# A change to a kernel

A Trainium2 kernel in raw Bass. Each change is traced through the code before it is run; then its result is given, and at the end why.

## The inputs

From the reference program:

~~~python
kernel_name = 'mk_xattn_ffn_d1_seqx_r8_16c7c4'
~~~

The reference program's inputs, by name, type and shape:

~~~text
x: float32 [4, 256, 256]
ctx_1024: float32 [4, 256, 128]
L0_xattn_in_proj_w: float32 [256, 128]
L0_xattn_conv_w: float32 [256, 1, 4]
L0_xattn_conv_b: float32 [256]
L0_xattn_x_proj_w: float32 [40, 256]
L0_xattn_dt_proj_w: float32 [256, 8]
L0_xattn_dt_proj_b: float32 [256]
L0_xattn_A_log: float32 [256, 16]
L0_xattn_D: float32 [256]
L0_ffn_gate_w: float32 [256, 16]
L0_ffn_expert_bias: float32 [16]
L0_ffn_shared_gate_w: float32 [256, 128]
L0_ffn_shared_up_w: float32 [256, 128]
L0_ffn_shared_down_w: float32 [128, 256]
L0_ffn_experts_gate_up: float32 [16, 256, 256]
L0_ffn_experts_down: float32 [16, 128, 256]
~~~

## The kernel

This version passes the check below. Parts that the changes do not touch are left out, as marked.

~~~python
from contextlib import ExitStack
import concourse.bass as bass
from concourse import mybir
import numpy as np
ALU = mybir.AluOpType
ACT = mybir.ActivationFunctionType
F32 = mybir.dt.float32
BF16 = mybir.dt.bfloat16
U32 = mybir.dt.uint32
AX_X = mybir.AxisListType.X
P = 128
LN2 = 0.6931471805599453
ATANH = (2.0000000012778267, 0.6666639578183403, 0.4002308285536912, 0.27970779753899433, 0.2818452560443701)
C4 = ATANH[4]
FACTORS = [(-r.real, r.imag ** 2) for r in np.roots(ATANH[::-1]) if r.imag > 0]
def block_kernel(nc, x, ctxT_in, inwT_in, taps_in, small_in, gu_in, dn_in, out):
    B, L, H = x.shape
    DM = ctxT_in.shape[0]
    K = taps_in.shape[1]
    E = gu_in.shape[1] - 1
    F = dn_in.shape[0]
    DI, NS, R = 256, 16, 8
    HB = DI // P
    LB = L // P
    NT = B * LB
    BH = 2
    TH = B // BH
    C = BH * L
    NBC = 2 * NS
    NPROJ = 3 * NBC + R
    TOPK = 2
    NJ = E + (TOPK * NT * P - E) // P
    SMALL = small_in.shape[1]
    assert C == 512 and DM == P and F == P and HB == 2 and LB == 2 and H == HB * P and NBC == 32
    EPS = 1e-5
    RING = 12
    BEHIND = 10
    HEAD = (6, 2)
    PE_HEAD = 6
    POOL_HEAD = (8, 2)
    WARM = (14, 12, 16, 9, 4, 6, 4, 5, 2)
    with ExitStack() as stack:
        def sb(name, shape, dt=F32):
            return stack.enter_context(nc.sbuf_tensor(name, shape, dt))
        def sem(name):
            return stack.enter_context(nc.semaphore(name))
        bank = [stack.enter_context(nc.psum_tensor(f"bank{i}", [P, 512], F32)) for i in range(8)]
# ... lines 48 to 51 left out
        x_sb = sb("x_sb", [P, B, LB, H])
        gu_sb = sb("gu_sb", [P, E + 1, HB, 2 * F])
        dn_sb = sb("dn_sb", [P, E + 1, H])
        def view(at, *dims):
            n = int(np.prod(dims))
            v = small[:, at:at + n]
            return v if len(dims) == 1 else v.rearrange(f"p (a b) -> p a b", a=dims[0])
# ... lines 59 to 64 left out
        ident = sb("ident", [P, P])
# ... lines 66 to 79 left out
        st6 = sb("st6", [P, NT, 6])
        mv = sb("mv", [P, NT, 2])
        ve = sb("ve", [P, NT])
        rstd = sb("rstd", [P, NT])
# ... lines 84 to 88 left out
        hc = products[:, 1]
        yz = du_sb
        xh = soft["abs"][:].rearrange("p a h c -> p (a h c)").rearrange("p (t d) -> p t d", t=NT)
        xhT = soft["relu"][:].rearrange("p a h c -> p (a h c)").rearrange("p (k t q) -> p k t q", k=HB, t=NT)
        o_sb = soft["t"][:].rearrange("p a h c -> p (a h c)").rearrange("p (t d) -> p t d", t=NT)
        picked = [soft["s"], soft["v"]]
        rows = scan_in[:].rearrange("p a c -> p (a c)")[:, 0:NJ * H].rearrange("p (j d) -> p j d", j=NJ)
        xh_dram = nc.dram_tensor("xh_dram", [NT * P, H], F32).ap()
        YROWS = (1 + TOPK) * NT * P
        y_dram = nc.dram_tensor("y_dram", [YROWS + NJ * P, H], F32).ap()
# ... lines 99 to 104 left out
        both = sb("both", [P, NT, E], BF16)
# ... lines 106 to 110 left out
        before = sb("before", [P, P], BF16)
# ... lines 112 to 175 left out
        dtu_ready = sem("dtu_ready")
        bn = sem("bn")
        var_ready = sem("var_ready")
        rstd_ready = sem("rstd_ready")
# ... lines 180 to 191 left out
        summed = sem("summed")
        yz_ready = sem("yz_ready")
        yz_T = sem("yz_T")
        x1_ready = sem("x1_ready")
        xh_ready = [sem(f"xh_ready{i}") for i in range(TH)]
        xh_out = sem("xh_out")
        consts_e = sem("consts_e")
# ... lines 199 to 241 left out
        decay_ps = [[bank[6], bank[7]], [bank[4], bank[5]]]
        yT_ps = [bank[6], bank[7], bank[2], bank[3]]
        xhT_ps = [[bank[4], bank[5]], [bank[6], bank[7]]]
        logit_ps = [bank[0], bank[1]]
        NTH = NT // TH
        def picked_rows(k):
            return picked[k][:].rearrange("p a h c -> p (a h c)").rearrange("p (t d) -> p t d", t=NT)
        def fetch_choice(engine, k):
            engine.wait_ge(y_out, 16 * NJ)
            for b in range(B):
                at = (1 + k) * NT * P + b * L
                engine.dma_start(picked_rows(k)[:, b * LB:(b + 1) * LB, :],
                                 y_dram[at:at + L, :].rearrange("(t p) d -> p t d", p=P)).then_inc((picked_first, picked_second)[k][b], 16)
        def act_stage(th, i, h):
            return th * 6 * HB + (HB * i + h + 1 if i < 2 else 2 * HB + 4 * h + i - 1)
        def dve_stage(th, i, h):
            return th * 4 * HB + (h + 1 if i == 0 else HB + 3 * h + i)
        block = stack.enter_context(nc.Block())
        @block.sync
        def _(sp):
            sp.dma_start(ctxT[:], ctxT_in).then_inc(in_first, 16)
            sp.dma_start(cw_rep[:], taps_in.partition_broadcast(P)).then_inc(in_taps, 16)
            sp.dma_start(x_sb[:], x.rearrange("b (t p) d -> p b t d", p=P)).then_inc(in_x, 16)
            sp.dma_start(gu_sb[:], gu_in).then_inc(in_ffn, 16)
            sp.dma_start(dn_sb[:], dn_in).then_inc(in_ffn, 16)
            for th in range(TH):
                sp.wait_ge(xh_ready[th], NTH)
                sp.dma_start(xh_dram[th * NTH * P:(th + 1) * NTH * P, :].rearrange("(t p) d -> p t d", p=P),
                             xh[:, th * NTH:(th + 1) * NTH, :]).then_inc(xh_out, 16)
            fetch_choice(sp, 0)
            for b in range(B):
                sp.wait_ge(o_ready, b + 1)
                sp.dma_start(out[b].rearrange("(t p) d -> p t d", p=P), o_sb[:, b * LB:(b + 1) * LB, :]).then_inc(out_done, 16)
            sp.wait_ge(out_done, 16 * B)
        @block.gpsimd
        def _(pool):
            nc.gpsimd.memset(ident[:], 0.0).then_inc(ident_zeroed, 1)
            nc.gpsimd.memset(minus_half[:], -0.5).then_inc(consts, 1)
            for i, c in enumerate((float(np.log(C4)), FACTORS[0][0], FACTORS[1][0])):
                nc.gpsimd.memset(soft_c[:, i:i + 1], c).then_inc(soft_consts, 1)
            pool.wait_ge(ident_zeroed, 1)
            nc.gpsimd.affine_select(out=ident[:], in_=ident[:], compare_op=ALU.not_equal, fill=1.0, base=0,
                                    pattern=[[-1, P]], channel_multiplier=1).then_inc(ident_ready, 1)
            nc.gpsimd.iota(expert_no[:], [[1, E]], base=0, channel_multiplier=0,
                           allow_small_or_imprecise_dtypes=True).then_inc(consts, 1)
            nc.gpsimd.iota(count_up[:], [[1, P]], base=0, channel_multiplier=0,
                           allow_small_or_imprecise_dtypes=True).then_inc(consts_e, 1)
            nc.gpsimd.iota(block_no[:], [[P, NT]], base=0, channel_multiplier=0,
                           allow_small_or_imprecise_dtypes=True).then_inc(consts_e, 1)
            nc.gpsimd.iota(row_no[:], [[0, 1]], base=0, channel_multiplier=1,
                           allow_small_or_imprecise_dtypes=True).then_inc(consts_e, 1)
            nc.gpsimd.iota(block_t[:], [[NT, TOPK], [1, NT]], base=NT, channel_multiplier=0,
                           allow_small_or_imprecise_dtypes=True).then_inc(consts_e, 1)
            nc.gpsimd.iota(spare_row[:], [[P, 32]], base=YROWS, channel_multiplier=1,
                           allow_small_or_imprecise_dtypes=True).then_inc(consts_e, 1)
            nc.gpsimd.memset(zeros_e[:], 0.0).then_inc(consts_e, 1)
            nc.gpsimd.memset(ones[:], 1.0).then_inc(consts_e, 1)
# ... lines 299 to 302 left out
            pool.wait_ge(var_ready, 1)
            nc.gpsimd.tensor_tensor(rstd[:], ve[:], minus_half[:], ALU.pow).then_inc(rstd_ready, 1)
            pool.wait_ge(in_small, 16)
            for k in range(TH * HB):
                th, h = divmod(k, HB)
                pool.wait_ge(u_ready, k + 1)
                nc.gpsimd.tensor_scalar(du_sb[:, th, h, :], u_sb[:, th, h, :], d_sb[:, h:h + 1], 1.0,
                                        ALU.mult, ALU.mult).then_inc(du_ready, 1)
            def step_input(th):
                for h in range(HB):
                    pool.wait_ge(soft_dve, dve_stage(th, 3, h))
                    nc.gpsimd.tensor_tensor(dtu_sb[:, th, h, :], dt_sb[:, th, h, :], u_sb[:, th, h, :],
                                            ALU.mult).then_inc(dtu_ready, 1)
            def drive(th, j, q):
                pool.wait_ge(brep_copied, j + 1)
                for h in range(HB):
                    if not (isinstance(j, int) and j < 2):
                        pool.wait_ge(scanned, HB * j - 2 * HB + h + 1)
                    nc.gpsimd.tensor_tensor(dbu[:, q, h, :], dtu_sb[:, th, h, :], brep[:, q, :],
                                            ALU.mult).then_inc(dbu_ready, 1)
            step_input(0)
            for th in range(TH):
                pool.wait_ge(dtu_ready, (th + 1) * HB)
                for n in range(POOL_HEAD[th]):
# ... lines 327 to 329 left out
                with pool.Fori(POOL_HEAD[th] // 2, NS // 2) as m:
                    for q in range(2):
                        drive(th, m * 2 + (th * NS + q), q)
            for th in range(TH):
                pool.wait_ge(var_ready, th + 2)
                ts = slice(th * NTH, (th + 1) * NTH)
                nc.gpsimd.tensor_tensor(rstd[:, ts], ve[:, ts], minus_half[:, ts], ALU.pow).then_inc(rstd_ready, 1)
            tk = token_of.rearrange("p k t c j -> p (k t) c j")
            b1 = block1.rearrange("p k t j -> p (k t) j")
            pool.wait_ge(block1_ready, 1)
            nc.gpsimd.tensor_scalar(tk[:, :, 0, :], b1, row_no[:, 0:1], 1.0, ALU.mult, ALU.mult).then_inc(token_of_ready, 1)
            nc.gpsimd.tensor_tensor(tk[:, :, 1, :], b1, block_t[:].rearrange("p k t -> p (k t)").unsqueeze(2)
                                    .to_broadcast([P, TOPK * NT, 32]), ALU.mult).then_inc(token_of_ready, 1)
            pool.wait_ge(xh_out, 16 * TH)
            pool.wait_ge(tokens_ready, 1)
            for j in range(NJ + BEHIND):
# ... lines 346 to 358 left out
        def _(act):
# ... lines 360 to 362 left out
            def make_u(k):
                th, h = divmod(k, HB)
                act.wait_ge(conv_done, k + 1)
                nc.scalar.activation(u_sb[:, th, h, :], conv_ps[k][:], ACT.Silu,
                                     bias=cb_sb[:, h:h + 1]).then_inc(u_ready, 1)
            def make_z(b):
                for h in range(HB):
                    t = b * HB + h
                    nc.scalar.activation(zs_sb[:, b // BH, h, (b % BH) * L:(b % BH + 1) * L], x_sb[:, b, h, :],
                                         ACT.Silu, bias=nmr[:, t:t + 1], scale=rstd[:, t:t + 1]).then_inc(z_ready, 1)
            act.wait_ge(in_small, 16)
            make_u(0)
# ... lines 375 to 384 left out
            def absolute(th):
                for h in range(HB):
                    act.wait_ge(dtp_done, HB * th + h + 1)
                    nc.scalar.activation(soft["abs"][:, th, h, :], dtp_ps[th * HB + h][:], ACT.Abs,
                                         bias=db_sb[:, h:h + 1]).then_inc(abs_ready, 1)
            def first_exps(th):
                for h in range(HB):
                    act.wait_ge(abs_ready, HB * th + h + 1)
                    nc.scalar.activation(soft["s"][:, th, h, :], soft["abs"][:, th, h, :], ACT.Exp,
                                         scale=-1.0).then_inc(soft_act, 1)
                for h in range(HB):
                    act.wait_ge(soft_act, act_stage(th, 0, h))
                    nc.scalar.activation(soft["t"][:, th, h, :], soft["s"][:, th, h, :], ACT.Ln,
                                         bias=1.0, scale=0.5).then_inc(soft_act, 1)
            def second_exps(th, h):
                w = {n: v[:, th, h, :] for n, v in soft.items()}
                act.wait_ge(soft_dve, dve_stage(th, 0, h))
                nc.scalar.activation(w["s"], w["v"], ACT.Exp, scale=-1.0, bias=soft_c[:, 0:1]).then_inc(soft_act, 1)
                act.wait_ge(soft_act, act_stage(th, 2, h))
                nc.scalar.activation(w["t"], w["s"], ACT.Square, scale=1.0 / C4).then_inc(soft_act, 1)
                act.wait_ge(soft_act, act_stage(th, 3, h))
                nc.scalar.activation(w["abs"], w["t"], ACT.Square, bias=soft_c[:, 1:2]).then_inc(soft_act, 1)
                nc.scalar.activation(w["v"], w["t"], ACT.Square, bias=soft_c[:, 2:3]).then_inc(soft_act, 1)
# ... lines 408 to 413 left out
            def decay(th, n, j, q):
                first = isinstance(j, int) and j < 2
                act.wait_ge(brep_made, j + 1)
                if not first:
                    act.wait_ge(dbu_ready, HB * j - HB)
                nc.scalar.copy(brep[:, q, :], b_ps[:]).then_inc(brep_copied, 1)
                if first:
                    act.wait_ge(decay_zeroed, HB * (q + 1))
                for h in range(HB):
                    if not first:
                        act.wait_ge(scanned, HB * j - 2 * HB + h + 1)
                    elif j == 0:
                        act.wait_ge(soft_dve, dve_stage(0, 3, h))
                    v = decay_ps[q][h][:].rearrange("p (b l) -> p b l", b=BH)[:, :, 1:]
                    d = dt_sb[:, th, h, :].rearrange("p (b l) -> p b l", b=BH)[:, :, 1:]
                    nc.scalar.activation(v, d, ACT.Exp, scale=A_sb[:, h, bass.ds(n, 1)]).then_inc(decay_ready, 1)
            act.wait_ge(a_ready, 1)
            for th in range(TH):
                if th >= 1:
                    act.wait_ge(soft_dve, dve_stage(th, 3, HB - 1))
                head = HEAD[th]
                for n in range(head):
                    decay(th, n, th * NS + n, n % 2)
                    if th == 0 and n == 1:
                        first_exps(1)
                    if th == 0 and n in (3, 5):
                        second_exps(1, (n - 3) // 2)
                with act.Fori(head // 2, NS // 2) as m:
                    for q in range(2):
                        decay(th, m * 2 + q, m * 2 + (th * NS + q), q)
            nc.scalar.preload_act_table(ACT.Sigmoid)
            def move_xhT(th):
                for k in range(HB):
                    act.wait_ge(xh_T, HB * th + k + 1)
                    nc.scalar.copy(xhT[:, k, th * NTH:(th + 1) * NTH, :].rearrange("p t q -> p (t q)"),
                                   xhT_ps[th][k][:]).then_inc(xh_c, 1)
            def sigmoid(th):
                act.wait_ge(logits, th + 1)
                nc.scalar.activation(score[:, th * NTH:(th + 1) * NTH, :].rearrange("p t e -> p (t e)"),
                                     logit_ps[th][:, 0:NTH * E], ACT.Sigmoid).then_inc(scored, 1)
            act.wait_ge(nmr_ready, 2)
            for t in range(NTH):
                nc.scalar.activation(xh[:, t, :], x_sb[:, t // LB, t % LB, :], ACT.Identity, bias=nmr[:, t:t + 1],
                                     scale=rstd[:, t:t + 1]).then_inc(xh_ready[0], 1)
            move_xhT(0)
            sigmoid(0)
            move_xhT(1)
            sigmoid(1)
            nc.scalar.preload_act_table(ACT.Silu)
            def gate(t):
                act.wait_ge(gu_made, t + 1)
                if t >= 2:
                    act.wait_ge(hm_ready, t - 1)
                nc.scalar.activation(sg[:, t % 2, :], bank[4 + t % 2][:, 0:F], ACT.Silu).then_inc(silu_done, 1)
            def move_hT(t):
                act.wait_ge(h_T, t + 1)
                if t >= 2:
                    act.wait_ge(down_done, t - 1)
                nc.scalar.copy(hT[:, t % 2, :], bank[6 + t % 2][:, 0:P]).then_inc(hT_ready, 1)
            for t in range(NT):
                gate(t)
                if t >= 1:
                    move_hT(t - 1)
            move_hT(NT - 1)
            def expert_gate(j, q):
                act.wait_ge(egu_made, j + 1)
                if not (isinstance(j, int) and j < 2):
                    act.wait_ge(ehm_ready, j - 1)
                nc.scalar.activation(sg[:, q, :], bank[2 + q][:, 0:F], ACT.Silu).then_inc(esilu_done, 1)
            def expert_hT(j, q):
                act.wait_ge(eh_T, j + 1)
                if not (isinstance(j, int) and j < 2):
                    act.wait_ge(edown_done, j - 1)
                nc.scalar.copy(hT[:, q, :], bank[4 + q][:, 0:P]).then_inc(ehT_ready, 1)
            def expert_y(j, q):
                act.wait_ge(edown_done, j + 1)
                nc.scalar.copy(rows[:, bass.ds(j, 1), :].rearrange("p a d -> p (a d)"), bank[6 + q][:, 0:H]).then_inc(y_moved, 1)
            expert_gate(0, 0)
            expert_gate(1, 1)
            expert_hT(0, 0)
            with act.Fori(1, NJ // 2) as m:
                for q in range(2):
                    expert_gate(m * 2 + q, q)
                    expert_hT(m * 2 + (q - 1), 1 - q)
                    expert_y(m * 2 + (q - 2), q)
            expert_gate(NJ - 1, 0)
            expert_hT(NJ - 2, 1)
            expert_y(NJ - 3, 0)
            expert_hT(NJ - 1, 0)
            expert_y(NJ - 2, 1)
            expert_y(NJ - 1, 0)
            fetch_choice(act, 1)
            act.wait_ge(weights_ready, 1)
            for t in range(NT):
                act.wait_ge(picked_second[t // LB], 16)
                nc.scalar.activation(picked_rows(1)[:, t, :], picked_rows(1)[:, t, :], ACT.Copy,
                                     scale=weight[:, 1, t:t + 1]).then_inc(second_weighted, 1)
        @block.vector
        def _(dve):
            dve.wait_ge(in_first, 32)
            dve.wait_ge(in_taps, 16)
            for h in range(HB):
                nc.vector.tensor_tensor(wkT[:, h, :, :], inwT[:, h, :].unsqueeze(1).to_broadcast([P, K, P]),
                                        cw_rep[:, h, :, :], ALU.mult).then_inc(taps_ready, 1)
            bn_count = [0]
            def stats(ts):
                for t in ts:
                    nc.vector.bn_stats(st6[:, t, :], x_sb[:, t // LB, t % LB, :]).then_inc(bn, 1)
                for i, t in enumerate(ts):
                    dve.wait_ge(bn, bn_count[0] + i + 1)
                    nc.vector.bn_aggr(mv[:, t, :], st6[:, t, :]).then_inc(bn, 1)
                bn_count[0] += 2 * len(ts)
                dve.wait_ge(bn, bn_count[0])
                nc.vector.tensor_scalar(ve[:, ts[0]:ts[-1] + 1], mv[:, ts[0]:ts[-1] + 1, 1], EPS, None,
                                        ALU.add).then_inc(var_ready, 1)
            dve.wait_ge(in_x, 16)
            stats(range(NT))
            dve.wait_ge(ident_ready, 1)
            idn = [ident[0:3 * NBC, q * NBC:(q + 1) * NBC] for q in range(3)]
            nc.vector.tensor_tensor(rowsel1[:], idn[0], idn[1], ALU.add).then_inc(rowsel1_ready, 1)
            dve.wait_ge(rowsel1_ready, 1)
            nc.vector.tensor_tensor(rowsel1[:], rowsel1[:], idn[2], ALU.add).then_inc(rowsel1_ready, 1)
            dve.wait_ge(rstd_ready, 1)
            nc.vector.scalar_tensor_tensor(out=nmr[:], in0=mv[:, :, 0], scalar=-1.0, in1=rstd[:],
                                           op0=ALU.mult, op1=ALU.mult).then_inc(nmr_ready, 1)
            dve.wait_ge(rowsel1_ready, 2)
            nc.vector.tensor_copy(rowsel[:], rowsel1[:].unsqueeze(2).to_broadcast([3 * NBC, NBC, P])).then_inc(rowsel_ready, 1)
            def copy_dl(th):
                dve.wait_ge(proj_done, th + 1)
                nc.vector.tensor_copy(dl_sb[3 * NBC:NPROJ, th, :], proj_ps[th][3 * NBC:NPROJ, :]).then_inc(dl_copied, 1)
            def split_bc(th):
                X = proj_ps[th][0:3 * NBC, :]
                c = 5 * th
                nc.vector.tensor_copy(bc3[:, th, :], X).then_inc(split, 1)
                dve.wait_ge(split, c + 1)
# ... lines 549 to 556 left out
            def relu(th):
                for h in range(HB):
                    dve.wait_ge(abs_ready, HB * th + h + 1)
                    nc.vector.tensor_scalar(soft["relu"][:, th, h, :], dtp_ps[th * HB + h][:], db_sb[:, h:h + 1], 0.0,
                                            ALU.add, ALU.max).then_inc(relu_ready, 1)
            def exponents(th):
                for h in range(HB):
                    dve.wait_ge(soft_act, act_stage(th, 1, h))
                    nc.vector.scalar_tensor_tensor(out=soft["v"][:, th, h, :], in0=soft["abs"][:, th, h, :], scalar=LN2,
                                                   in1=soft["t"][:, th, h, :], op0=ALU.add, op1=ALU.add).then_inc(soft_dve, 1)
            def step_size(th, h):
                w = {n: v[:, th, h, :] for n, v in soft.items()}
                dve.wait_ge(soft_act, act_stage(th, 5, h))
                for i, (n, m, (_, d)) in enumerate((("v", "s", FACTORS[1]), ("abs", "v", FACTORS[0]))):
                    nc.vector.scalar_tensor_tensor(out=w["v"], in0=w[n], scalar=d, in1=w[m],
                                                   op0=ALU.add, op1=ALU.mult).then_inc(soft_dve, 1)
                    dve.wait_ge(soft_dve, dve_stage(th, i + 1, h))
                dve.wait_ge(relu_ready, HB * th + h + 1)
                nc.vector.tensor_tensor(dt_sb[:, th, h, :], w["v"], w["relu"], ALU.add).then_inc(soft_dve, 1)
            def zero_decays(q):
                for h in range(HB):
                    nc.vector.memset(decay_ps[q][h][:].rearrange("p (b l) -> p b l", b=BH)[:, :, 0:1],
                                     0.0).then_inc(decay_zeroed, 1)
            copy_dl(0)
            split_bc(0)
            relu(0)
            dve.wait_ge(u_ready, TH * HB)
            zero_decays(0)
            copy_dl(1)
# ... lines 586 to 591 left out
            relu(1)
            dve.wait_ge(relu_ready, HB * TH)
            zero_decays(1)
            def scan(j, q):
# ... lines 596 to 604 left out
                for h in range(HB):
                    dve.wait_ge(scanned, HB * j + h + 1)
                    if not first:
                        dve.wait_ge(summed, HB * j - 2 * HB + h + 1)
                    nc.vector.tensor_tensor(hc[:, q, h, :], hst[:, h, :], c_ps[:], ALU.mult).then_inc(hc_ready, 1)
            def gate_y(th):
                dve.wait_ge(z_ready, NT)
                dve.wait_ge(summed, HB * NS * (th + 1))
                for h in range(HB):
                    nc.vector.tensor_tensor(yz[:, th, h, :], y_ps[h][:], zs_sb[:, th, h, :], ALU.mult).then_inc(yz_ready, 1)
            for th in range(TH):
                scan(th * NS, 0)
                if th >= 1:
                    gate_y(th - 1)
                for n in range(1, HEAD[th]):
                    scan(th * NS + n, n % 2)
                    if th == 0 and n == 1:
                        exponents(1)
                    if th == 0 and n in (3, 5):
                        step_size(1, (n - 3) // 2)
                with dve.Fori(HEAD[th] // 2, NS // 2) as m:
                    for q in range(2):
                        scan(m * 2 + (th * NS + q), q)
            def residual(b):
                dve.wait_ge(yz_T, b + 1)
                xv = x_sb[:, b, :, :]
                nc.vector.tensor_tensor(xv, yT_ps[b][:].rearrange("p (t d) -> p t d", t=LB), xv, ALU.add).then_inc(x1_ready, 1)
            def norm(ts):
                for t in ts:
                    dve.wait_ge(rstd_ready, t // NTH + 2)
                    nc.vector.tensor_scalar(xh[:, t, :], x_sb[:, t // LB, t % LB, :], mv[:, t, 0:1], rstd[:, t:t + 1],
                                            ALU.subtract, ALU.mult).then_inc(xh_ready[1], 1)
            for b in range(BH):
                residual(b)
            dve.wait_ge(x1_ready, BH)
            stats(range(NTH))
            gate_y(TH - 1)
            dve.wait_ge(rstd_ready, 2)
            nc.vector.scalar_tensor_tensor(out=nmr[:, 0:NTH], in0=mv[:, 0:NTH, 0], scalar=-1.0, in1=rstd[:, 0:NTH],
                                           op0=ALU.mult, op1=ALU.mult).then_inc(nmr_ready, 1)
            for b in range(BH, B):
                residual(b)
            dve.wait_ge(x1_ready, B)
            stats(range(NTH, NT))
            norm(range(NTH, NT))
            step = [0]
            def link(ins):
                step[0] += 1
                ins.then_inc(route, 1)
                dve.wait_ge(route, step[0])
            def shared(t):
                dve.wait_ge(silu_done, t + 1)
                if t >= 2:
                    dve.wait_ge(h_T, t - 1)
                nc.vector.tensor_tensor(hm[:, t % 2, :], bank[4 + t % 2][:, F:2 * F], sg[:, t % 2, :],
                                        ALU.mult).then_inc(hm_ready, 1)
            for th in range(TH):
                ts = slice(th * NTH, (th + 1) * NTH)
                dve.wait_ge(scored, th + 1)
                link(nc.vector.tensor_tensor(biased[:, ts], score[:, ts], bias_sb.unsqueeze(1).to_broadcast([P, NTH, E]), ALU.add))
                for t in range(ts.start, ts.stop):
                    nc.vector.max(top[:, t, :], biased[:, t, :]).then_inc(route, 1)
                step[0] += NTH
                for t in range(ts.start, ts.stop):
                    dve.wait_ge(route, step[0] - ts.stop + t + 1)
                    nc.vector.max_index(topi[:, t, :], top[:, t, :], biased[:, t, :]).then_inc(route, 1)
                step[0] += NTH
                dve.wait_ge(route, step[0])
                link(nc.vector.tensor_copy(topf[:, :, ts], topi[:, ts, 0:TOPK].rearrange("p t k -> p k t")))
                for k in range(TOPK):
                    nc.vector.tensor_tensor(chosen[:, k, ts], expert_no[:].unsqueeze(1).to_broadcast([P, NTH, E]),
                                            topf[:, k, ts].unsqueeze(2).to_broadcast([P, NTH, E]), ALU.is_equal).then_inc(route, 1)
                step[0] += TOPK
                dve.wait_ge(route, step[0])
                nc.vector.tensor_tensor(both[:, ts], chosen[:, 0, ts], chosen[:, 1, ts], ALU.add).then_inc(both_ready, 1)
            flat = chosen[:].rearrange("p k t e -> p k (t e)")
            pflat = prod[:].rearrange("p k t e -> p k (t e)")
# ... lines 682 to 699 left out
            link(nc.vector.tensor_copy(hi_f[:], slot_hi[:]))
            link(nc.vector.tensor_copy(lo_f[:], slot_lo[:]))
            lo = lo_f[:].rearrange("p k t -> p (k t)").unsqueeze(2).to_broadcast([P, TOPK * NT, P])
            hi = hi_f[:].rearrange("p k t -> p (k t)").unsqueeze(2).to_broadcast([P, TOPK * NT, 32])
            nc.vector.tensor_tensor(block1.rearrange("p k t j -> p (k t) j"),
                                    count_up[:, 0:32].unsqueeze(1).to_broadcast([P, TOPK * NT, 32]), hi,
                                    ALU.is_equal).then_inc(block1_ready, 1)
            shared(2)
            for k in range(TOPK):
                nc.vector.tensor_tensor(place[:, k], count_up[:].unsqueeze(1).to_broadcast([P, NT, P]),
                                        lo_f[:, k, :].unsqueeze(2).to_broadcast([P, NT, P]), ALU.is_equal).then_inc(base_ready, 1)
                if k == 0:
                    shared(3)
            link(nc.vector.tensor_tensor(past, upto[:].unsqueeze(1).to_broadcast([P, 32, E]),
                                         count_up[:, 0:32].unsqueeze(2).to_broadcast([P, 32, E]), ALU.is_le))
            shared(4)
            dve.wait_ge(inverted, 1)
            link(nc.vector.tensor_copy(inv_lo[:], bank[3][:, 256:256 + 32]))
            link(nc.vector.scalar_tensor_tensor(out=inv_f[:], in0=bank[3][:, 256 + 32:256 + 64], scalar=float(P), in1=inv_lo[:],
                                                op0=ALU.mult, op1=ALU.add))
            link(nc.vector.tensor_copy(inv_u[:], inv_f[:]))
            nc.vector.tensor_scalar(from_u[:], inv_u[:], NT * P - 1, None, ALU.bitwise_and).then_inc(tokens_ready, 1)
            link(nc.vector.tensor_reduce(expert_f[:], past, AX_X, ALU.add))
            link(nc.vector.tensor_scalar(expert_g[:], expert_f[:], float(E - 1), 1.0, ALU.min, ALU.add))
            nc.vector.tensor_copy(expert_u[:], expert_g[:]).then_inc(experts_ready, 1)
            shared(5)
            def open_o(i):
                dve.wait_ge(down_done, 2 * i + 2)
                nc.vector.tensor_tensor(o_sb.rearrange("p t d -> p (t d)")[:, i * 512:(i + 1) * 512], bank[i][:],
                                        x_sb[:].rearrange("p b t d -> p (b t d)")[:, i * 512:(i + 1) * 512],
                                        ALU.add).then_inc(o_base, 1)
            open_o(0)
            shared(6)
            open_o(1)
            shared(7)
            open_o(2)
            open_o(3)
            link(nc.vector.scalar_tensor_tensor(out=spare[:], in0=inv_f[:], scalar=1.0, in1=spare_row[:],
                                                op0=ALU.is_lt, op1=ALU.mult))
            link(nc.vector.tensor_tensor(to_f[:], spare[:], inv_f[:], ALU.add))
            nc.vector.tensor_copy(to_u[:], to_f[:]).then_inc(targets_ready, 1)
            def move_rows(j, q):
                dve.wait_ge(rows_T, j + 1)
                if not (isinstance(j, int) and j < 2):
                    dve.wait_ge(egu_made, j - 1)
                nc.vector.tensor_copy(rowsT[:, q, :, :], bank[q][:, 0:H].rearrange("p (k s) -> p k s", k=HB)).then_inc(rowsT_ready, 1)
            def expert_gated(j, q):
                dve.wait_ge(esilu_done, j + 1)
                if not (isinstance(j, int) and j < 2):
                    dve.wait_ge(eh_T, j - 1)
                nc.vector.tensor_tensor(hm[:, q, :], bank[2 + q][:, F:2 * F], sg[:, q, :], ALU.mult).then_inc(ehm_ready, 1)
            move_rows(0, 0)
            for j in range(2):
                move_rows(j + 1, 1 - j)
                expert_gated(j, j)
# ... lines 755 to 769 left out
            for t in range(NT):
                dve.wait_ge(picked_first[t // LB], 16)
                nc.vector.scalar_tensor_tensor(out=o_sb[:, t, :], in0=picked_rows(0)[:, t, :], scalar=weight[:, 0, t:t + 1],
                                               in1=o_sb[:, t, :], op0=ALU.mult, op1=ALU.add).then_inc(first_added, 1)
                if t % LB == LB - 1:
                    ts = slice(t + 1 - LB, t + 1)
                    dve.wait_ge(first_added, t + 1)
                    dve.wait_ge(second_weighted, t + 1)
                    nc.vector.tensor_tensor(o_sb[:, ts, :], o_sb[:, ts, :], picked_rows(1)[:, ts, :],
                                            ALU.add).then_inc(o_ready, 1)
        @block.tensor
        def _(pe):
            def conv(k):
                th, h = divmod(k, HB)
                pe.wait_ge(taps_ready, h + 1)
                for i in range(K):
                    last = nc.tensor.matmul(conv_ps[k][:], wkT[:, h, i, :], ctxT[:, th * BH:(th + 1) * BH, i:i + L],
                                            start=(i == 0), stop=(i == K - 1))
                last.then_inc(conv_done, 1)
            def proj(th):
                pe.wait_ge(u_ready, (th + 1) * HB)
                for h in range(HB):
                    last = nc.tensor.matmul(proj_ps[th][0:NPROJ, :], projT[:, h, :], u_sb[:, th, h, :],
                                            start=(h == 0), stop=(h == HB - 1))
                last.then_inc(proj_done, 1)
            def steps(th):
                pe.wait_ge(dl_copied, th + 1)
                for h in range(HB):
                    nc.tensor.matmul(dtp_ps[th * HB + h][:], dpT[:, h, :], dl_sb[3 * NBC:NPROJ, th, :],
                                     start=True, stop=True).then_inc(dtp_done, 1)
            pe.wait_ge(ident_ready, 1)
            def keep_warm(at, n):
                for _ in range(n):
                    nc.tensor.matmul(at[:, 0:P], ident[:], ident[:], start=True, stop=True)
            keep_warm(c_ps, WARM[0])
            pe.wait_ge(in_first, 32)
# ... lines 806 to 814 left out
            def spread_b(th, n, j):
                if not (isinstance(j, int) and j == 0):
                    pe.wait_ge(brep_copied, j)
                nc.tensor.matmul(b_ps[:], sel(n), bc3[:, th, :], start=True, stop=True).then_inc(brep_made, 1)
            def spread_c(th, n, j):
                if not (isinstance(j, int) and j == 0):
                    pe.wait_ge(hc_ready, HB * j)
                nc.tensor.matmul(c_ps[:], sel(n + NS), bc3[:, th, :], start=True, stop=True).then_inc(crep_made, 1)
            def sel(m):
                return rowsel[:, m, :] if isinstance(m, int) else \
                    rowsel[:].rearrange("r n q -> r (n q)")[:, bass.ds(m * P, P)]
            def add_state(j, q, opens=False):
                for h in range(HB):
                    nc.tensor.matmul(y_ps[h][:], ident[:], hc[:, q, h, :], start=opens, stop=False,
                                     skip_group_check=True).then_inc(summed, 1)
            def add_du(th, h):
                pe.wait_ge(du_ready, HB * th + h + 1)
                nc.tensor.matmul(y_ps[h][:], ident[:], du_sb[:, th, h, :], start=False, stop=False, skip_group_check=True)
            pe.wait_ge(rowsel_ready, 1)
            pe.wait_ge(split, 5)
# ... lines 835 to 837 left out
            keep_warm(y_ps[0], WARM[1])
            for th in range(TH):
                j0 = th * NS
                spread_b(th, 1, j0 + 1)
# ... lines 842 to 846 left out
                for n in range(1, PE_HEAD):
                    spread_b(th, n + 1, j0 + n + 1)
                    spread_c(th, n, j0 + n)
                    if n == 1 and th >= 1:
                        pe.wait_ge(yz_ready, HB * th)
                    elif n == 1:
                        pe.wait_ge(split, 5 * TH)
                    add_state(j0 + n - 1, (n - 1) % 2, opens=(n == 1))
                    if n in (3, 5):
                        add_du(th, (n - 3) // 2)
                with pe.Fori(PE_HEAD // 2, NS // 2 - 1) as m:
                    for q in range(2):
                        n = m * 2 + q
                        spread_b(th, n + 1, n + (j0 + 1))
                        spread_c(th, n, n + j0)
                        add_state(n + (j0 - 1), 1 - q)
                spread_b(th, NS - 1, j0 + NS - 1)
                spread_c(th, NS - 2, j0 + NS - 2)
                add_state(j0 + NS - 3, 1)
                if th + 1 < TH:
                    spread_b(th + 1, 0, j0 + NS)
                spread_c(th, NS - 1, j0 + NS - 1)
                add_state(j0 + NS - 2, 0)
            def turn_y(b):
                th, i = divmod(b, BH)
                for t in range(LB):
                    for h in range(HB):
                        last = nc.tensor.transpose(yT_ps[b][:, t * H + h * P:t * H + (h + 1) * P],
                                                   yz[:, th, h, i * L + t * P:i * L + (t + 1) * P], ident[:])
                last.then_inc(yz_T, 1)
            for b in range(BH):
                turn_y(b)
            pe.wait_ge(hc_ready, TH * NS * HB)
            add_state(TH * NS - 1, 1)
            keep_warm(xhT_ps[0][1], WARM[3])
            pe.wait_ge(brep_copied, TH * NS)
            pe.wait_ge(yz_ready, HB * TH)
            for b in range(BH, B):
                turn_y(b)
            def turn_xh(th):
                for t in range(th * NTH, (th + 1) * NTH):
                    pe.wait_ge(xh_ready[th], t % NTH + 1)
                    for k in range(HB):
                        last = nc.tensor.transpose(xhT_ps[th][k][:, (t % NTH) * P:(t % NTH + 1) * P],
                                                   xh[:, t, k * P:(k + 1) * P], ident[:])
                        if t % NTH == NTH - 1:
                            last.then_inc(xh_T, 1)
            def router(th):
                pe.wait_ge(xh_c, HB * (th + 1))
                for t in range(NTH):
                    for k in range(HB):
                        last = nc.tensor.matmul(logit_ps[th][:, t * E:(t + 1) * E], xhT[:, k, th * NTH + t, :], gatew_sb[:, k, :],
                                                start=(k == 0), stop=(k == HB - 1))
                last.then_inc(logits, 1)
            turn_xh(0)
            keep_warm(logit_ps[0], WARM[4])
            router(0)
            keep_warm(logit_ps[1], WARM[5])
            turn_xh(1)
            router(1)
            pe.wait_ge(in_ffn, 32)
            def gate_up(t):
                if t >= 2:
                    pe.wait_ge(hm_ready, t - 1)
                for k in range(HB):
                    last = nc.tensor.matmul(bank[4 + t % 2][:, 0:2 * F], xhT[:, k, t, :], gu_sb[:, 0, k, :],
                                            start=(k == 0), stop=(k == HB - 1))
                last.then_inc(gu_made, 1)
            def turn(t):
                pe.wait_ge(hm_ready, t + 1)
                if t >= 2:
                    pe.wait_ge(hT_ready, t - 1)
                nc.tensor.transpose(bank[6 + t % 2][:, 0:P], hm[:, t % 2, :], ident[:]).then_inc(h_T, 1)
            def down(t):
                pe.wait_ge(hT_ready, t + 1)
                nc.tensor.matmul(bank[t // 2][:, (t % 2) * H:(t % 2 + 1) * H], hT[:, t % 2, :], dn_sb[:, 0, :],
                                 start=True, stop=True).then_inc(down_done, 1)
            def count():
                pe.wait_ge(both_ready, TH)
                pe.wait_ge(consts_e, 8)
                bf = both[:].rearrange("p t e -> p (t e)")
                at = bank[3]
                nc.tensor.matmul(at[:, 0:NT * E], before[:], bf, start=True, stop=False, skip_group_check=True)
                for t in range(NT):
                    rest = NT - 1 - t
                    if rest:
                        nc.tensor.matmul(at[:, (t + 1) * E:NT * E], ones[:], both[:, t:t + 1, :].to_broadcast([P, rest, E]),
                                         start=False, stop=False, skip_group_check=True)
                    last = nc.tensor.matmul(at[:, NT * E:NT * E + E], ones[:], both[:, t, :],
                                            start=False, stop=(t == NT - 1), skip_group_check=True)
                last.then_inc(counted, 1)
            def invert():
                pe.wait_ge(token_of_ready, 2)
                for i in range(TOPK * NT):
                    k, t = divmod(i, NT)
                    if t == 0:
                        pe.wait_ge(base_ready, k + 1)
                    last = nc.tensor.matmul(bank[3][:, 256:256 + 64], place[:, k, t, :],
                                            token_of[:, k, t, :, :].rearrange("p c j -> p (c j)"),
                                            start=(i == 0), stop=(i == TOPK * NT - 1))
                last.then_inc(inverted, 1)
            gate_up(0)
            gate_up(1)
            keep_warm(bank[6], WARM[6])
            count()
            keep_warm(bank[0], WARM[7])
            turn(0)
# ... lines 954 to 978 left out
            def shift_experts(j):
                nc.tensor.reg_mov(before_last, last_one)
                nc.tensor.reg_mov(last_one, current)
                nc.tensor.reg_mov(current, upcoming)
            def load_upcoming(j):
                nc.tensor.reg_load(upcoming, expert_u[0:1, bass.ds(j, 1)])
            def turn_rows(j, q, g, n):
                if isinstance(j, int) and j < 2:
                    pe.wait_ge(o_base, j + 1)
                pe.wait_ge(gathered[g], n)
                if not (isinstance(j, int) and j < 2):
                    pe.wait_ge(rowsT_ready, j - 1)
                for k in range(HB):
                    last = nc.tensor.transpose(bank[q][:, k * P:(k + 1) * P],
                                               ring[:, g, k * P:(k + 1) * P], ident[:])
                last.then_inc(rows_T, 1)
            def expert_gate_up(j, q):
                e = nc.tensor.snap(current, min_val=1, max_val=E)
                pe.wait_ge(rowsT_ready, j + 1)
                if isinstance(j, int) and j < 2:
                    pe.wait_ge(o_base, j + 3)
                if not (isinstance(j, int) and j < 2):
                    pe.wait_ge(ehm_ready, j - 1)
                for k in range(HB):
                    last = nc.tensor.matmul(bank[2 + q][:, 0:2 * F], rowsT[:, q, k, :],
                                            gu_sb[:].rearrange("p e k f -> p (e k f)")[:, bass.ds(e * (HB * 2 * F) + k * 2 * F, 2 * F)],
                                            start=(k == 0), stop=(k == HB - 1))
                last.then_inc(egu_made, 1)
            def expert_turn(j, q):
                pe.wait_ge(ehm_ready, j + 1)
                if not (isinstance(j, int) and j < 2):
                    pe.wait_ge(ehT_ready, j - 1)
                nc.tensor.transpose(bank[4 + q][:, 0:P], hm[:, q, :], ident[:]).then_inc(eh_T, 1)
            def expert_down(j, q):
                e = nc.tensor.snap(before_last, min_val=1, max_val=E)
                pe.wait_ge(ehT_ready, j + 1)
                if not (isinstance(j, int) and j < 2):
                    pe.wait_ge(y_moved, j - 1)
                nc.tensor.matmul(bank[6 + q][:, 0:H], hT[:, q, :],
                                 dn_sb[:].rearrange("p e f -> p (e f)")[:, bass.ds(e * H, H)],
                                 start=True, stop=True).then_inc(edown_done, 1)
            def step(j, i, n):
                shift_experts(j)
                if not isinstance(j, int) or j + 1 < NJ:
                    turn_rows(j + 1, (i + 1) % 2, (i + 1) % RING, n)
                if not isinstance(j, int) or j < NJ:
                    expert_gate_up(j, i % 2)
                    load_upcoming(j + 1)
                if not isinstance(j, int) or 1 <= j < NJ + 1:
                    expert_turn(j - 1, (i - 1) % 2)
                if not isinstance(j, int) or j >= 2:
                    expert_down(j - 2, i % 2)
# ... lines 1031 to 1042 left out
def lay_out(i):
    P = 128
    def blocks(a):
        return np.ascontiguousarray(a.reshape(2, P, -1).transpose(1, 0, 2))
    ctx, w_in, conv_w = i["ctx_1024"], i["L0_xattn_in_proj_w"], i["L0_xattn_conv_w"]
    B, L, DM = ctx.shape
    DI, _, K = conv_w.shape
# ... lines 1050 to 1054 left out
    R = dp.shape[1]
# ... lines 1056 to 1063 left out
    F = i["L0_ffn_shared_gate_w"].shape[1]
# ... lines 1065 to 1068 left out
    dn = np.ascontiguousarray(dn.transpose(1, 0, 2))
    return {"x": i["x"], "ctxT": ctxT, "inwT": inwT, "taps": taps, "small": np.ascontiguousarray(small), "gu": gu, "dn": dn}
def kernel(**inputs):
    import concourse.bacc as _bacc
    from concourse.bass_utils import run_bass_kernel_spmd as _run
    nc = _bacc.Bacc("TRN2", target_bir_lowering=False, num_devices=1)
    arrays, args = {}, []
    for name, a in lay_out({k: np.asarray(v) for k, v in inputs.items()}).items():
        a = np.ascontiguousarray(a)
        arrays[f"in_{name}_dram"] = a
        args.append(nc.dram_tensor(f"in_{name}_dram", a.shape, mybir.dt.from_np(a.dtype), kind="ExternalInput").ap())
    args.append(nc.dram_tensor("out_0_dram", inputs["x"].shape, F32, kind="ExternalOutput").ap())
    block_kernel(nc, *args)
    r = _run(nc, [arrays], core_ids=[0])
    return r.results[0]["out_0_dram"]
~~~

## The check

Each version is built for the chip and then run in the instruction-level simulator with its race detector on. The run must end, and the outputs must be finite and agree with the reference within bounds. A version can fail by a data race, a semaphore race, a deadlock, NaN or inf, wrong values, a read of memory that it has not written, or a refusal by the build. The simulator fills memory that was never written with NaN and refuses most reads of bytes that still belong to an earlier tile.

## Change 1, to the kernel above

~~~diff
--- before.py
+++ after.py
@@ -459,6 +459,9 @@
             sigmoid(0)
             move_xhT(1)
             sigmoid(1)
+            act.wait_ge(xh_ready[1], NTH)
+            for b in range(BH, B):
+                nc.scalar.copy(x_sb[:, b, :, :], yT_ps[b][:].rearrange("p (t d) -> p t d", t=LB)).then_inc(x1_ready, 1)
             nc.scalar.preload_act_table(ACT.Silu)
             def gate(t):
                 act.wait_ge(gu_made, t + 1)
@@ -516,9 +519,13 @@
                 nc.vector.tensor_tensor(wkT[:, h, :, :], inwT[:, h, :].unsqueeze(1).to_broadcast([P, K, P]),
                                         cw_rep[:, h, :, :], ALU.mult).then_inc(taps_ready, 1)
             bn_count = [0]
-            def stats(ts):
+            def x_rows(t):
+                return x_sb[:, t // LB, t % LB, :]
+            def summed_rows(t):
+                return yT_ps[t // LB][:, (t % LB) * H:(t % LB + 1) * H]
+            def stats(ts, of=x_rows):
                 for t in ts:
-                    nc.vector.bn_stats(st6[:, t, :], x_sb[:, t // LB, t % LB, :]).then_inc(bn, 1)
+                    nc.vector.bn_stats(st6[:, t, :], of(t)).then_inc(bn, 1)
                 for i, t in enumerate(ts):
                     dve.wait_ge(bn, bn_count[0] + i + 1)
                     nc.vector.bn_aggr(mv[:, t, :], st6[:, t, :]).then_inc(bn, 1)
@@ -632,20 +639,19 @@
             def norm(ts):
                 for t in ts:
                     dve.wait_ge(rstd_ready, t // NTH + 2)
-                    nc.vector.tensor_scalar(xh[:, t, :], x_sb[:, t // LB, t % LB, :], mv[:, t, 0:1], rstd[:, t:t + 1],
+                    nc.vector.tensor_scalar(xh[:, t, :], summed_rows(t), mv[:, t, 0:1], rstd[:, t:t + 1],
                                             ALU.subtract, ALU.mult).then_inc(xh_ready[1], 1)
             for b in range(BH):
                 residual(b)
             dve.wait_ge(x1_ready, BH)
+            gate_y(TH - 1)
             stats(range(NTH))
-            gate_y(TH - 1)
             dve.wait_ge(rstd_ready, 2)
             nc.vector.scalar_tensor_tensor(out=nmr[:, 0:NTH], in0=mv[:, 0:NTH, 0], scalar=-1.0, in1=rstd[:, 0:NTH],
                                            op0=ALU.mult, op1=ALU.mult).then_inc(nmr_ready, 1)
             for b in range(BH, B):
-                residual(b)
-            dve.wait_ge(x1_ready, B)
-            stats(range(NTH, NT))
+                dve.wait_ge(yz_T, b + 1)
+            stats(range(NTH, NT), summed_rows)
             norm(range(NTH, NT))
             step = [0]
             def link(ins):
@@ -724,6 +730,7 @@
             nc.vector.tensor_copy(expert_u[:], expert_g[:]).then_inc(experts_ready, 1)
             shared(5)
             def open_o(i):
+                dve.wait_ge(x1_ready, B)
                 dve.wait_ge(down_done, 2 * i + 2)
                 nc.vector.tensor_tensor(o_sb.rearrange("p t d -> p (t d)")[:, i * 512:(i + 1) * 512], bank[i][:],
                                         x_sb[:].rearrange("p b t d -> p (b t d)")[:, i * 512:(i + 1) * 512],
@@ -880,9 +887,17 @@
             add_state(TH * NS - 1, 1)
             keep_warm(xhT_ps[0][1], WARM[3])
             pe.wait_ge(brep_copied, TH * NS)
-            pe.wait_ge(yz_ready, HB * TH)
             for b in range(BH, B):
-                turn_y(b)
+                nc.tensor.matmul(yT_ps[b][:], ident[:], x_sb[:, b, :, :], start=True, stop=False, skip_group_check=True)
+            for h in range(HB):
+                pe.wait_ge(yz_ready, HB * (TH - 1) + h + 1)
+                for b in range(BH, B):
+                    for t in range(LB):
+                        col = (b - BH) * L + t * P
+                        last = nc.tensor.matmul(yT_ps[b][:, t * H + h * P:t * H + (h + 1) * P], yz[:, TH - 1, h, col:col + P],
+                                                ident[:], start=False, stop=(h == HB - 1), skip_group_check=True)
+                    if h == HB - 1:
+                        last.then_inc(yz_T, 1)
             def turn_xh(th):
                 for t in range(th * NTH, (th + 1) * NTH):
                     pe.wait_ge(xh_ready[th], t % NTH + 1)
@@ -923,6 +938,7 @@
                                  start=True, stop=True).then_inc(down_done, 1)
             def count():
                 pe.wait_ge(both_ready, TH)
+                pe.wait_ge(x1_ready, B)
                 pe.wait_ge(consts_e, 8)
                 bf = both[:].rearrange("p t e -> p (t e)")
                 at = bank[3]
~~~

### Trace

1. The diff, hunk by hunk.
 - ACT: after `sigmoid(1)`, a wait on `xh_ready[1]` and two copies of `yT_ps[2]`, `yT_ps[3]` (bank[2], bank[3]) into `x_sb[:, 2]`, `x_sb[:, 3]`, incrementing `x1_ready`.
 - DVE: `stats` takes a row source, either `x_rows` (SBUF) or `summed_rows` (PSUM).
 - DVE: `norm` reads `summed_rows(t)`; `gate_y(TH - 1)` goes before `stats(range(NTH))`; `residual(2)` and `residual(3)` and the `x1_ready` wait for B go; waits on `yz_T` remain.
 - DVE: `open_o` waits `x1_ready` for B.
 - PE: the wait `yz_ready >= HB * TH` and `turn_y(2)`, `turn_y(3)` become two opening matmuls of `x_sb` and eight accumulating matmuls of `yz`.
 - PE: `count()` waits `x1_ready` for B.

2. Constants: C == 512 and BH = 2 give L = 256. LB = 2 and HB = 2 give H = 256. `yT_ps` has four entries indexed by b, B = 4, so NT = 8, TH = 2 and NTH = 4.

3. Does the new PE sequence compute x + y? For b = 2, `matmul(yT_ps[b][:], ident[:], x_sb[:, b, :, :], start=True ...)` yields ident.T @ x, which is x laid as t*256 + d over 512 fp32 columns, exactly one 2 KiB bank. Next, lhsT is `yz[:, 1, h, col:col + P]` (channel by token) and rhs is `ident`, so the product is token by channel, which is the transpose. For b=2, t=0, h=0: col 0, output columns 0:128. For b=2, t=1, h=1: col 128, output 384:512. For b=3, t=1, h=1: col 384, output 384:512. The old `turn_y` used `i * L + t * P` and `t * H + h * P` with i = b - BH, so the indices agree. The values match.

4. Do the accumulate bits hold? The Trainium skill's PSUM page says a first matmul clears the bits of the whole bank on the written quadrants and then sets those it writes. The opener covers 128 partitions and 512 columns, so every later `start=False` adds. Bank[2] and bank[3] are separate, so the second opener does not clear the first's bits. MATMULs complete in program order by the TensorE page. No partial sum is lost.

5. Operand legality: moving `[P, 2, 256]` fp32 into a 512-column bank resembles `conv`, where `ctxT[:, ..., i:i + L]` has the same rank. `bn_stats` and `tensor_scalar` each take one PSUM input; their scalars `mv` and `rstd` lie in SBUF. ScalarE reads PSUM and writes fp32 SBUF. All are permitted.

6. Is `x_sb` loaded when PE reads it? PE has no printed `in_x` wait here, but `pe.wait_ge(hc_ready, TH * NS * HB)` = 64 precedes, and DVE issued those products after `dve.wait_ge(in_x, 16)`. Batches 2 and 3 still hold plain x, because their residuals are gone and ACT's overwrite is later. The transitive chain closes the read.

7. The removed `yz_ready` wait: could an opener overwrite a bank still being read? Banks 2 and 3 may have belonged to `b_ps`, `c_ps` or `y_ps`, whose definitions are left out. Kept waits: `hc_ready` 64 covers DVE's last read of `c_ps`; `brep_copied` 32 covers ACT's last read of `b_ps`. `y_ps` is read by `gate_y(1)`, and only the removed wait covered that before the opener. If `y_ps` sat in banks 2 and 3, the opener would collide. The printed lines do not place it there: `decay_ps` holds 4 to 7, leaving four banks for `b_ps`, `c_ps` and two `y_ps`, and the `brep_copied` wait sits directly before writes to banks 2 and 3, which fits `b_ps` there. The place stays unproved, since the deciding lines are left out.

8. PE waits in the loop: h=0 needs `yz_ready` 3, h=1 needs 4. `gate_y(0)` gives 1 and 2; `gate_y(1)` gives 3 and 4 in h order. Each wait therefore guards the `yz` half it reads. `yz_T` is incremented inside the b loop at h=1, giving 3 after b=2 and 4 after b=3; DVE waits for both before `stats`. Those counts are consistent.

9. `gate_y(1)` moved ahead of `stats(range(4))`: it waits `z_ready` 8 and `summed` 64. PE's `add_state(31, 1)` needs only `hc_ready` and lies before the openers, so no cycle forms. It overwrites `du_sb[:, 1]`, which `add_du(1, h)` read; those matmuls precede the last `summed` increments.

10. Statistics counts: `var_ready` goes 1, 2, 3 as before, Pool raises `rstd_ready` to 2 and 3, and `norm` for t=4..7 waits 4 // 4 + 2 = 3. `bn_count` is computed as before. `summed_rows(4)` is `yT_ps[2][:, 0:256]` and `summed_rows(7)` is `yT_ps[3][:, 256:512]`; both hold the finished sum.

11. ACT's copies: `act.wait_ge(xh_ready[1], NTH)` follows all four DVE `norm` reads, which follow `yz_T` 4. PE has finished reading the old `x_sb`, and DVE has left banks 2 and 3, so neither an SBUF race nor a bank collision exists. ACT's own `make_z` reads of these rows are complete too, as `gate_y` waited `z_ready` 8 on that chain.

12. `x1_ready` has two incrementing engines. Can ACT meet DVE's wait for 2? ACT increments only after `xh_ready[1]` 4, which DVE issues after that wait. The wait for 4 needs two from each engine. No ambiguous meeting arises.

13. Among the later users of banks 2 and 3: `count()` writes bank[3] and now waits `x1_ready` 4; `down(4)` to `down(7)` write banks 2 and 3. The order after `turn(0)` is left out, but `count()` is issued before it on PE, so ACT's reads are done. Before `count()`, the routers use banks 0 and 1, `turn_xh` 4 to 7, `gate_up` 4 and 5, and the warm matmuls 0, 1 and 6. None touches 2 or 3.

14. Could `count()` deadlock? ACT's copies follow `sigmoid(1)`, which needs `logits` 2 from `router(1)`, ahead of `count()` on PE. ACT does not wait for `gu_made` until after the copies. DVE's `open_o` wait needs the same copies, and reads all of `x_sb` after them. The cycle question closes.

15. Residuals 0 and 1 still write `x_sb[:, 0:2]` and read banks 6 and 7 before `turn_xh(1)`, which waits on DVE's `xh_ready[1]`. `preload_act_table(ACT.Silu)` follows the copies; Copy is filler in every set, by the ScalarE page.

16. No fault follows from the printed lines. The riskiest access is the opener into banks 2 and 3 before `yz_ready` 4; `hc_ready` 64 and `brep_copied` 32 close it if those banks were `b_ps` and `c_ps`, which the kept wait suggests. The forecast is a pass, with the unseen place of `y_ps` as the remaining doubt.

Verdict before the run: it passes the check (chance of passing: 86 in 100).

### Result

The version passed the check.

## Why change 1 passed

A near version failed with a data race:

~~~text
PsumBankConflict: PSUM bank conflict (core 0): PE WRITE(bank3) and the earlier Activation READ(bank3) both use PSUM bank 3, partitions 0-31, and nothing orders them: the earlier instruction is Activation instruction #151 and engine PE is only synchronized with Activation instructions through #149.
Prior Instruction I-754 : ACT TensorCopy out=[dt.float32@x_sb_set+1536:[[2048, 128], [1, 512]]] in=[dt.float32@bank3_set:[[512, 128], [1, 512]]]  update:S[x1_ready]++1
[cut]
~~~

From that version to this one:

~~~diff
--- before.py
+++ after.py
@@ -939,4 +939,5 @@
             def count():
                 pe.wait_ge(both_ready, TH)
+                pe.wait_ge(x1_ready, B)
                 pe.wait_ge(consts_e, 8)
                 bf = both[:].rearrange("p t e -> p (t e)")
~~~

The easiest place to break is bank 3. Change 1 makes Activation a late reader of `yT_ps[3]`, which is `bank[3]`: its copies into `x_sb[:, 2]` and `x_sb[:, 3]` come after `sigmoid(1)` and after `act.wait_ge(xh_ready[1], NTH)`. The next printed PE writer of that bank is `count()`, whose first matmul goes to `at = bank[3]`.

In this version `count()` holds `pe.wait_ge(x1_ready, B)`. The value 4 needs two increments from `residual(0)` and `residual(1)` on DVE and one from each ACT copy, so both copies have finished reading before PE writes. In the near version that line is absent, and `both_ready` comes from DVE after `scored`, which `sigmoid` raises before the copies. The message says exactly this: PE WRITE(bank3) against the ACT read that updates `x1_ready`, with PE synchronized with Activation only through #149 while the copy is #151.

In the earlier passing kernel DVE read these banks in `residual`, ahead of its `both_ready` increments, so that wait sufficed. The rule, from the PSUM skill page, is that two engines on one bank and quadrant must be ordered; the message applies it.

On a chip. No chip run of this version is shown, and a pass in the simulator leaves that open.

The trace in hindsight. The forecast was right. Step 13 decided it: `count()` writes `bank[3]` "and now waits `x1_ready` 4"; step 12 supports it by counting two increments from each engine, and step 14 rules out a cycle. Step 7 rested on a guess: the definitions of `b_ps`, `c_ps` and `y_ps` are left out, and the trace placed them by the kept `brep_copied` wait. The pass settles that doubt for the check: the openers into banks 2 and 3 met no conflict without the old `yz_ready` wait. Step 13 also rested on `count()` standing before the left-out lines on PE, which the printed order shows.

To carry over. When a PSUM bank's last read moves to another engine, check that the bank's next writer is synchronized with that engine through that read, as by a wait on a semaphore raised by it; a wait on the former reader's later work no longer covers it unless the former reader had itself waited for that read.
